# A change to a kernel

A Trainium2 kernel in raw Bass. Each change is traced through the code before it is run; then its result is given, and at the end why.

## The inputs

From the reference program:

~~~python
kernel_name = 'mk_hybrid_d1_jaxref_r8_817ec0'
~~~

The reference program's inputs, by name, type and shape:

~~~text
L0_attn_a_data: float32 [2, 512, 512]
L0_attn_a_mask: int32 [512, 512]
L0_attn_a_weight: float32 [512, 512]
L0_attn_a_bias: float32 [512]
L0_attn_b_in_proj_w: float32 [18560, 512]
L0_attn_b_conv_w: float32 [10240, 1, 4]
L0_attn_b_conv_b: float32 [10240]
L0_attn_b_dt_bias: float32 [128]
L0_attn_b_A_log: float32 [128]
L0_attn_b_D: float32 [128]
L0_attn_b_norm_w: float32 [8192]
L0_attn_b_out_proj_w: float32 [512, 8192]
L0_ffn_gate_w: int32 [512, 1792]
L0_ffn_gate_z: int32 [4, 1792]
L0_ffn_gate_s: float32 [4, 1792]
L0_ffn_up_w: int32 [512, 1792]
L0_ffn_up_z: int32 [4, 1792]
L0_ffn_up_s: float32 [4, 1792]
L0_ffn_down_w: int32 [1792, 512]
L0_ffn_down_z: int32 [14, 512]
L0_ffn_down_s: float32 [14, 512]
~~~

## The kernel

This version passes the check below. Parts that the changes do not touch are left out, as marked.

~~~python
from contextlib import ExitStack
import concourse.bass as bass
from concourse import mybir
# ... lines 4 to 10 stand in the diff
AX_X = mybir.AxisListType.X
B, S, D = 2, 512, 512
T = B * S // P
KT = D // P
# ... lines 15 to 19 left out
GU = 2 * KT * P
H, HD, NS, CS = 128, 64, 128, 128
G = 8
INNER = H * HD
CONV = INNER + 2 * G * NS
GATE_T, X_T, B_T, C_T, DT_T = 0, INNER // P, 2 * INNER // P, 2 * INNER // P + G, 2 * INNER // P + 2 * G
TAPS = 4
CPB = S // CS
HG = H // G
PAD = TAPS - 1
QG = HG // 2
PAIR = 2 * HD
JP = INNER // PAIR
K = B * JP
OFFC = CPB - 1
HALF = 4
# ... lines 36 to 42 stand in the diff
        def scope():
            inner = ExitStack()
            def sb(name, shape, dt=F32):
                return inner.enter_context(nc.sbuf_tensor(name, shape, dt))
            return inner, sb
        def banks(name):
            inner = ExitStack()
            return inner, [inner.enter_context(nc.psum_tensor(f"{name}{i}", [P, 512], F32)) for i in range(8)]
        banks_ctx, bank = banks("bank")
        ident = ctx.enter_context(nc.sbuf_tensor("ident", [P, P], F32))
        tri = ctx.enter_context(nc.sbuf_tensor("tri", [P, P], F32))
        ones = ctx.enter_context(nc.sbuf_tensor("ones", [P, P], F32))
# ... lines 55 to 87 left out
        def norm_center(wait, api, n, t):
# ... lines 89 to 91 left out
            api.tensor_scalar(n.xn[:, t % 2], n.x[:, t], n.mv[:, t, 0:1], n.rstd[:, t:t + 1],
                              ALU.subtract, ALU.mult).then_inc(n.xn_done, 1)
# ... lines 94 to 101 left out
        def norm_high(act, n, t):
            act.wait_ge(n.turned, t + 1)
            nc.scalar.activation(n.lnt[:, 0, :, t * P:(t + 1) * P],
                                 bank[4 + t % 4][:].rearrange("p (k c) -> p k c", k=KT),
                                 ACT.Copy).then_inc(n.hi_done, 1)
        def norm_low(dve, n, t):
            dve.wait_ge(n.hi_done, t + 1)
            nc.vector.tensor_tensor(n.lnt[:, 1, :, t * P:(t + 1) * P],
                                    bank[4 + t % 4][:].rearrange("p (k c) -> p k c", k=KT),
                                    n.lnt[:, 0, :, t * P:(t + 1) * P].bitcast(F32),
                                    ALU.subtract).then_inc(n.lo_done, 1)
        x_sb_ctx = ExitStack()
        xr = x_sb_ctx.enter_context(nc.sbuf_tensor("xr", [P, T, D], F32))
        ysq = x_sb_ctx.enter_context(nc.sbuf_tensor("ysq", [P, B * S], F32))
        eps_row = x_sb_ctx.enter_context(nc.sbuf_tensor("eps_row", [P, T], F32))
        class FfnTiles:
# ... lines 118 to 138 left out
            def load_gu(self, sp, p, j):
                def row(a):
                    return a[bass.ds(2 * p + j, 1)]
                sp.dma_start(self.gu_q[j][:], row(gu_w).rearrange("o p c -> p (o c)")).then_inc(self.gu_loaded[j], 16)
                sp.dma_start(self.gu_zr[j][:], row(gu_z).to_broadcast([P, GU])).then_inc(self.gu_loaded[j], 16)
                sp.dma_start(self.gu_sr[j][:], row(gu_s).to_broadcast([P, GU])).then_inc(self.gu_loaded[j], 16)
            def load_dn(self, sp, p, j):
                def row(a):
                    return a[bass.ds(2 * p + j, 1)]
                sp.dma_start(self.dn_q[:, j], row(dn_w).rearrange("o p c -> p (o c)")).then_inc(self.dn_loaded[j], 16)
                sp.dma_start(self.dn_zr[:, j], row(dn_z).to_broadcast([P, D])).then_inc(self.dn_loaded[j], 16)
                sp.dma_start(self.dn_sr[:, j], row(dn_s).to_broadcast([P, D])).then_inc(self.dn_loaded[j], 16)
        def ffn(name, tiles, dst, lead, also_load=None, also_after=None):
# ... lines 152 to 169 left out
            with nc.Block() as block:
# ... lines 171 to 186 left out
                def _(dve):
# ... lines 188 to 205 left out
                    def hidden(p, j, half):
# ... lines 207 to 212 left out
                        nc.vector.tensor_tensor(h[:, j, 1, half * TOK:(half + 1) * TOK], hf[:, half],
                                                h[:, j, 0, half * TOK:(half + 1) * TOK].bitcast(F32),
                                                ALU.subtract).then_inc(h_lo, 1)
# ... lines 216 to 257 left out
                def _(act):
                    def high_gu(p, j):
# ... lines 260 to 262 left out
                        nc.scalar.activation(gu[:, j, 0], gu_f[:], ACT.Copy).then_inc(gu_hi, 1)
                    def high_dn(p, j, first):
# ... lines 265 to 267 left out
                        nc.scalar.activation(dn[:, j, 0], dn_f[:], ACT.Copy).then_inc(dn_hi, 1)
# ... lines 269 to 294 left out
                def _(pe):
                    def body(p, last, first=False):
                        for j in range(2):
                            for half in range(2):
# ... lines 299 to 307 left out
                                for part, dst, done in ((0, g_bank, g_mm), (1, u_bank, u_mm)):
                                    for i, (k, (a, b)) in enumerate((k, ab) for k in range(KT) for ab in PASSES):
                                        c = (part * KT + k) * P
                                        mm = nc.tensor.matmul(dst[half][:], gu[:, j, b, c:c + P],
                                                              lnt[:, a, k, half * TOK:(half + 1) * TOK],
                                                              start=(i == 0), stop=(i == 3 * KT - 1))
                                    mm.then_inc(done, 1)
                        pe.wait_ge(dn_lo, 2 * p + 2)
                        for t in range(T):
# ... lines 317 to 320 left out
                            for i, (j, (a, b)) in enumerate((j, ab) for j in range(2) for ab in PASSES):
                                mm = nc.tensor.matmul(dn_bank[t % 4][:], h[:, j, a, t * P:(t + 1) * P], dn[:, j, b],
                                                      start=(i == 0), stop=(i == 5))
                            mm.then_inc(dn_mm, 1)
                    lead.tensor(pe, n)
                    body(0, False, True)
                    with pe.Fori(1, PAIRS - 1) as p:
                        body(p, False)
                    body(PAIRS - 1, True)
        NR, WR, WOR, OR = 2, 4, 2 * HALF - 1, 2 * HALF
# ... lines 331 to 344 stand in the diff
        d_col = sb("d_col", [P, JP])
        dtb_col = sb("dtb_col", [P, 1])
        m_stats = sb("m_stats", [P, T, 6])
        w_raw = sb("w_raw", [P, NR, KT * P])
        w_sb = sb("w_sb", [P, WR, 2, KT * P], F32R)
        m_w, m_stats_done = sem("m_weights_loaded"), sem("m_stats_done")
        w_loaded = [sem(f"w_loaded{j}") for j in range(NR)]
        def load_early(sp):
            sp.dma_start(cw[:], conv_w).then_inc(m_w, 16)
            sp.dma_start(cb[:], conv_b).then_inc(m_w, 16)
# ... lines 355 to 361 stand in the diff
            nc.vector.bn_stats(m_stats[:, t], xr[:, t]).then_inc(m_stats_done, 1)
        f1 = FfnTiles("f1", xr, False)
        na.lnt = f1.lnt
        scope_w, sb = scope()
        wa = sb("wa", [P, 2, KT, D], F32R)
        class Mixing:
# ... lines 368 to 371 left out
            mm, biased, res = sem("a_mm"), sem("a_biased"), sem("a_res")
            NB = D // BLK
            def sync(self, sp, tiles):
                x_tiles = x_in.rearrange("(t p) d -> p t d", p=P)
                sp.dma_start(mask_sb[:], mask_t).then_inc(self.mask_loaded, 16)
# ... lines 377 to 379 left out
                sp.dma_start(bias_sb[:], bias_a.to_broadcast([P, D])).then_inc(self.biased_in, 16)
# ... lines 381 to 383 left out
            def gpsimd(self, pool, n, low_gu):
                nc.gpsimd.memset(ident[:], 0.0).then_inc(consts_zero, 1)
# ... lines 386 to 405 left out
            def vector(self, dve, n, deq_gu):
# ... lines 407 to 425 left out
                for k in range(KT):
                    on = block_on[:, k * self.NB:(k + 1) * self.NB]
                    nc.vector.tensor_tensor(wa_raw[:, k].rearrange("p (n c) -> p n c", c=BLK),
                                            wa_raw[:, k].rearrange("p (n c) -> p n c", c=BLK),
                                            on.rearrange("p (m o) -> p m o", o=1).to_broadcast([P, self.NB, BLK]),
                                            ALU.mult).then_inc(self.masked, 1)
# ... lines 432 to 451 left out
                def feed(t):
                    dve.wait_ge(self.mm, t + 1)
# ... lines 454 to 468 left out
            def scalar(self, act, n, high_gu):
# ... lines 470 to 473 left out
                for k in range(KT):
                    act.wait_ge(self.masked, k + 1)
                    nc.scalar.activation(wa[:, 0, k], wa_raw[:, k], ACT.Copy).then_inc(self.hi, 1)
# ... lines 477 to 490 left out
            def mix(self, pe, t):
# ... lines 492 to 501 left out
                last.then_inc(self.mm, 1)
# ... lines 503 to 530 left out
        ffn("f1", f1, x_mid, Mixing(), load_early, mixer_stats)
        scope_w.close()
        f1.scope.close()
        acc = xr
        scope_s, sb = scope()
# ... lines 536 to 542 stand in the diff
        ARG = psum.enter_context(nc.psum_tensor("arg", [P, 2, S], F32))
        XT = psum.enter_context(nc.psum_tensor("xt", [P, S], F32))
        ST = psum.enter_context(nc.psum_tensor("st", [P, S], F32))
        YT = psum.enter_context(nc.psum_tensor("yt", [P, S], F32))
        xc = sb("xc", [P, 3, S])
        sz = sb("sz", [P, 3, S])
# ... lines 549 to 556 stand in the diff
        x_dec = sb("x_dec", [P, OFFC * PAIR])
        state = sb("state", [P, OFFC, PAIR])
        y = sb("y", [P, 2, S])
        scope_p, sbp = scope()
# ... lines 561 to 566 stand in the diff
        dt_h = sbp("dt_h", [P, B * S])
        a_dt = sbp("a_dt", [P, B, CPB * H])
        cum = sbp("cum", [P, T, CS])
# ... lines 570 to 577 stand in the diff
        wo_raw = sb("wo_raw", [P, 2, D])
        wo = sb("wo", [P, WOR, 2, D], F32R)
        ygs = sb("ygs", [P, OR, 2, S], F32R)
        scope_s.close()
        early.close()
        f2 = FfnTiles("f2", acc, True)
        e_x = sem("e_x_loaded")
# ... lines 585 to 608 stand in the diff
        yg_done, yg_hi, yg_lo = sem("yg_done"), sem("yg_hi"), sem("yg_lo")
        out_mm, acc_done = sem("out_mm"), sem("acc_done")
        NG = K // QG
        def need(eng, s, n):
            if n > 0:
                eng.wait_ge(s, n)
        def batch(k):
            return k // JP
        def pair(k):
            return k % JP
        def group(n):
            return n % G
        def bc_units(k):
            n, q = k // QG + 1, k % QG
# ... lines 623 to 632 left out
        RINGED = {}
# ... lines 634 to 656 left out
        RING_AT = sorted(RINGED, key=RINGED.get)
        def ring_bank(banked):
            return RING[RINGED[banked] % 3]
        def w_tile(unit):
            kind, i = unit
            if kind in "bc":
                return (B_T if kind == "b" else C_T) + group(i)
            return (X_T if kind == "x" else GATE_T) + pair(i)
        def unit_batch(unit):
            kind, i = unit
            return i // G if kind in "bc" else batch(i)
        def wo_of(k):
            return [k - 2] if 2 <= k <= K + 1 else []
        with nc.Block() as block:
            @block.sync
            def _(sp):
                def load_units(k):
                    for unit in units_of(k):
                        u = UNIT[unit]
                        if u < NR:
                            continue
                        sp.wait_ge(w_lo, u - NR + 1)
# ... lines 679 to 689 stand in the diff
                                 .rearrange("(o h) t -> o h t", o=1).to_broadcast([P, 2, OFFC * CS]))\
                        .then_inc(e_loaded[k % 2], 16)
# ... lines 692 to 707 stand in the diff
                    if k + 1 < K:
                        load_args(k + 1)
                    if k >= 1:
                        load_out(k - 1)
                sp.wait_ge(prj_mm, NU)
                f2.load_gu(sp, 0, 0)
                sp.dma_start(f2.x_end[:], x_mid.rearrange("(t p) d -> p t d", p=P)).then_inc(e_x, 16)
            @block.tensor
            def _(pe):
                def ring_free(banked):
                    at = RINGED[banked] - 3
                    if at < 0:
                        return
                    kind, i = RING_AT[at]
                    if kind in ("x", "b", "c"):
                        pe.wait_ge(conv_done, CONVED[kind, i] + 1)
                    elif kind == "z":
# ... lines 725 to 729 left out
                    else:
                        pe.wait_ge(acc_done, CPB * i[0] + i[1] + 1)
                def project(unit):
# ... lines 733 to 735 left out
                    for i, (k, (wp, xp)) in enumerate((k, ab) for k in range(KT) for ab in PASSES):
                        mm = nc.tensor.matmul(dst[:], w_sb[:, u % WR, wp, k * P:(k + 1) * P],
                                              lnt[:, xp, k, b * S:(b + 1) * S],
                                              start=(i == 0), stop=(i == 3 * KT - 1))
                    mm.then_inc(prj_mm, 1)
                def gram(n):
# ... lines 742 to 744 left out
                    for c in range(CPB):
                        mm = nc.tensor.matmul(dst[:, c * CS:(c + 1) * CS], bc[:, n % 2, 0, c * CS:(c + 1) * CS],
                                              bc[:, n % 2, 1, c * CS:(c + 1) * CS], start=True, stop=True)
                    mm.then_inc(gram_mm, 1)
                    ring_free(("btok", n))
                    dst = ring_bank(("btok", n))
                    for c in range(OFFC):
# ... lines 752 to 766 stand in the diff
                        pe.wait_ge(decq_done, B)
                    need(pe, xdec_done, k)
                    need(pe, xdt_done, k)
                    for c in range(CPB):
                        mm = nc.tensor.transpose(XT[:, c * CS:(c + 1) * CS], xc[:, k % 3, c * CS:(c + 1) * CS],
                                                 ident[:])
                    mm.then_inc(xt_mm, 1)
                def states(k):
                    pe.wait_ge(xdec_done, k + 1)
                    pe.wait_ge(btok_done, k // QG + 1)
                    if k == 0:
                        pe.wait_ge(last_done, B)
                    need(pe, st_done, k)
                    for c in range(OFFC):
                        mm = nc.tensor.matmul(ST[:, c * PAIR:(c + 1) * PAIR],
                                              b_tok[:, k // QG % 2, c * NS:(c + 1) * NS],
                                              x_dec[:, c * PAIR:(c + 1) * PAIR], start=True, stop=True)
                    mm.then_inc(st_mm, 1)
                def outputs(k):
                    pe.wait_ge(em_done, k + 1)
# ... lines 787 to 790 left out
                    for c in range(CPB):
                        for h in range(2):
                            at = (2 * c + h) * HD
                            mm = nc.tensor.matmul(YT[h * HD:(h + 1) * HD, c * CS:(c + 1) * CS],
# ... lines 795 to 798 left out
                        for h in range(2):
                            mm = nc.tensor.matmul(YT[h * HD:(h + 1) * HD, c * CS:(c + 1) * CS],
# ... lines 801 to 803 left out
                    mm.then_inc(yt_mm, 1)
                def project_out(i, t):
# ... lines 806 to 809 left out
                    for m, (j, (yp, wp)) in enumerate((j, ab) for j in range(HALF * i, HALF * (i + 1))
                                                      for ab in PASSES):
                        mm = nc.tensor.matmul(dst[:], ygs[:, j % OR, yp, t * P:(t + 1) * P], wo[:, j % WOR, wp],
                                              start=(m == 0), stop=(m == 3 * HALF - 1))
                    mm.then_inc(out_mm, 1)
                def turn_norm(t):
# ... lines 816 to 818 left out
                    for k in range(KT):
                        mm = nc.tensor.transpose(LN_BANK[t][:, k * P:(k + 1) * P], m_xn[:, t % 4, k * P:(k + 1) * P],
                                                 ident[:])
                    mm.then_inc(m_turned, 1)
                def project_dt(b):
                    pe.wait_ge(m_lo, 4 * b + 4)
                    pe.wait_ge(wdt_lo, 1)
                    for i, (k, (wp, xp)) in enumerate((k, ab) for k in range(KT) for ab in PASSES):
                        mm = nc.tensor.matmul(ARG[:, b], wdt[:, wp, k * P:(k + 1) * P], lnt[:, xp, k, b * S:(b + 1) * S],
                                              start=(i == 0), stop=(i == 3 * KT - 1))
                    mm.then_inc(dt_mm, 1)
                def turn_dt():
                    pe.wait_ge(dt_done, 1)
                    for b in range(B):
                        for c in range(CPB):
                            at = b * S + c * CS
                            mm = nc.tensor.transpose((XT, ST)[b][:, c * H:(c + 1) * H], dt_h[:, at:at + CS], ident[:])
                        mm.then_inc(dtt_mm, 1)
                def cumulate():
                    for b in range(B):
                        pe.wait_ge(adt_done, b + 1)
                        for c in range(CPB):
# ... lines 841 to 846 stand in the diff
                    for b in range(B):
                        nc.tensor.matmul((ST, YT)[b][:], ones[:],
                                         pre[:, b * S:(b + 1) * S],
                                         start=True, stop=True).then_inc(last_mm, 1)
                def turn_dec():
                    pe.wait_ge(dec_done, 1)
                    for b in range(B):
                        need(pe, decq_done, b)
                        for c in range(CPB):
                            at = b * S + c * CS
                            mm = nc.tensor.transpose(XT[:, c * H:(c + 1) * H], dec_h[:, at:at + CS],
                                                     ident[:])
                        mm.then_inc(dect_mm, 1)
# ... lines 860 to 866 left out
                project(("c", 0))
                project(("x", 0))
                turn_dt()
# ... lines 870 to 875 stand in the diff
                for k in range(STEPS):
                    if 0 < k < K - 1:
                        project(("x", k + 1))
# ... lines 879 to 885 stand in the diff
                    if k + 1 < K:
                        project(("z", k + 1))
                    if k < K:
# ... lines 889 to 894 left out
            def _(act):
                def w_high(unit):
                    u = UNIT[unit]
                    act.wait_ge(w_loaded[u % NR], 16 * (u // NR + 1))
                    need(act, prj_mm, u - WR + 1)
                    nc.scalar.activation(w_sb[:, u % WR, 0], w_raw[:, u % NR], ACT.Copy).then_inc(w_hi, 1)
                def tap(unit):
                    kind, i = unit
# ... lines 903 to 907 left out
                    else:
                        need(act, ce_done, QG * (i - 1))
                        dst = bc[:, i % 2, "bc".index(kind)]
                    nc.scalar.activation(dst, ring_bank(unit)[:], ACT.Identity, bias=cb[:, tile:tile + 1],
                                         scale=cw[:, tile, PAD:PAD + 1]).then_inc(tap_done, 1)
# ... lines 913 to 915 left out
                def activate_z(k):
                    act.wait_ge(prj_mm, UNIT["z", k] + 1)
                    need(act, yg_lo, k - 2)
                    nc.scalar.activation(sz[:, k % 3], ring_bank(("z", k))[:], ACT.Silu).then_inc(silu_z, 1)
                def activate_bc(n):
                    act.wait_ge(conv_done, CONVED["c", n] + 1)
                    part = bc[:, n % 2].rearrange("p i t -> p (i t)")
                    nc.scalar.activation(part, part, ACT.Silu).then_inc(silu_bc, 1)
                def copy_btok(n):
                    act.wait_ge(btok_mm, n + 1)
                    need(act, st_mm, QG * (n - 1))
# ... lines 927 to 937 stand in the diff
                def y_high(k):
                    act.wait_ge(yg_done, k + 1)
                    if k >= OR:
                        act.wait_ge(out_mm, CPB * ((k - OR) // HALF + 1))
                    nc.scalar.activation(ygs[:, k % OR, 0], sz[:, k % 3], ACT.Copy).then_inc(yg_hi, 1)
                def wo_high(j):
                    act.wait_ge(wo_loaded[j % 2], 16 * (j // 2 + 1))
                    if j >= WOR:
                        act.wait_ge(out_mm, CPB * ((j - WOR) // HALF + 1))
                    nc.scalar.activation(wo[:, j % WOR, 0], wo_raw[:, j % 2], ACT.Copy).then_inc(wo_hi, 1)
                def norm_high(t):
# ... lines 949 to 959 stand in the diff
                        w_high(("c", 0))
                act.wait_ge(a_in, 16)
                nc.scalar.activation(a_neg[:], a_neg[:], ACT.Exp).then_inc(softplus, 1)
                w_high(("x", 0))
                act.wait_ge(pre_done, B + 1)
# ... lines 965 to 970 stand in the diff
                w_high(("x", 1))
                tap(("x", 0))
                for b in range(B):
# ... lines 974 to 988 stand in the diff
                activate_bc(0)
                activate_x(0)
# ... lines 991 to 997 stand in the diff
                    for unit in ahead[0:1]:
                        w_high(unit)
                    for j in wo_of(k):
                        wo_high(j)
                    if 0 < k < K - 1:
# ... lines 1003 to 1005 left out
                    if k < K:
# ... lines 1007 to 1009 left out
                    if 1 <= k <= K:
                        y_high(k - 1)
                        square(k - 1)
                    if k + 1 < K:
# ... lines 1014 to 1022 left out
            def _(dve):
                def conv(unit):
                    kind, i = unit
# ... lines 1026 to 1037 left out
                def mask_gram(n):
                    dve.wait_ge(gram_mm, n + 1)
                    nc.vector.tensor_tensor(
# ... lines 1041 to 1043 left out
                        ALU.mult).then_inc(gt_done, 1)
                def by_head(a, n):
                    return a.rearrange("p c (h o) -> p (c h) o", o=1).to_broadcast([P, n, HD])
                def scale_x(k):
                    dve.wait_ge(xt_mm, k + 1)
                    if k == 0:
                        dve.wait_ge(adt_done, 2 * B)
                        dve.wait_ge(decq_done, B)
                    need(dve, st_mm, k)
                    nc.vector.tensor_tensor(x_dec[:].rearrange("p (m q) -> p m q", q=HD),
                                            XT[:, 0:OFFC * PAIR].rearrange("p (m q) -> p m q", q=HD),
                                            by_head(dec_q[:, k, 0:OFFC], 2 * OFFC), ALU.mult)\
                        .then_inc(xdec_done, 1)
                    need(dve, yt_mm, k)
                    nc.vector.tensor_tensor(x_dt[:].rearrange("p (m q) -> p m q", q=HD),
                                            XT[:].rearrange("p (m q) -> p m q", q=HD),
                                            by_head(dt_q[:, k], 2 * CPB), ALU.mult).then_inc(xdt_done, 1)
                def carry(k):
                    dve.wait_ge(st_mm, k + 1)
                    if k == 0:
                        dve.wait_ge(last_done, B)
                    need(dve, yt_mm, k)
                    nc.vector.tensor_copy(state[:, 0], ST[:, 0:PAIR]).then_inc(st_part, 1)
                    for c in range(1, OFFC):
                        dve.wait_ge(st_part, (2 * OFFC - 2) * k + 2 * c - 1)
                        for h in range(2):
                            at = 2 * pair(k) + h
                            last = c == OFFC - 1 and h == 1
# ... lines 1072 to 1078 stand in the diff
                def decay_c(k):
                    dve.wait_ge(e_loaded[k % 2], 16 * (k // 2 + 1))
                    dve.wait_ge(silu_bc, k // QG + 1)
                    c_off = bc[:, k // QG % 2, 1, CS:S]
                    nc.vector.tensor_tensor(ce[:, k % 2], ce[:, k % 2],
                                            c_off.rearrange("p (o t) -> p o t", o=1)
                                            .to_broadcast([P, 2, OFFC * CS]), ALU.mult).then_inc(ce_done, 1)
                def mask_em(k):
                    dve.wait_ge(exp_done, k + 1)
                    dve.wait_ge(gt_done, k // QG + 1)
                    need(dve, yt_mm, k)
                    nc.vector.tensor_tensor(
                        em[:], ARG[:],
                        gt[:, k // QG % 2].rearrange("p (o t) -> p o t", o=1).to_broadcast([P, 2, S]),
                        ALU.mult).then_inc(em_done, 1)
                def gate(k):
                    j = pair(k)
                    dve.wait_ge(yt_mm, k + 1)
                    need(dve, ysq_done, k - 1)
                    nc.vector.scalar_tensor_tensor(out=y[:, k % 2], in0=xc[:, k % 3], scalar=d_col[:, j:j + 1],
                                                   in1=YT[:], op0=ALU.mult, op1=ALU.add).then_inc(y_done, 1)
                    dve.wait_ge(y_done, k + 1)
                    dve.wait_ge(silu_z, k + 1)
                    nc.vector.scalar_tensor_tensor(out=sz[:, k % 3], in0=y[:, k % 2],
                                                   scalar=nw[:, j:j + 1], in1=sz[:, k % 3],
                                                   op0=ALU.mult, op1=ALU.mult).then_inc(yg_done, 1)
                def y_low(k):
                    dve.wait_ge(yg_hi, k + 1)
                    nc.vector.tensor_tensor(ygs[:, k % OR, 1], sz[:, k % 3], ygs[:, k % OR, 0].bitcast(F32), ALU.subtract).then_inc(yg_lo, 1)
                def accumulate(i, t):
                    at = batch(HALF * i) * CPB + t
                    dve.wait_ge(out_mm, CPB * i + t + 1)
                    if i > 0:
                        dve.wait_ge(acc_done, CPB * (i - 1) + t + 1)
                    if HALF * i % JP == 0:
                        nc.vector.tensor_copy(acc[:, at], ring_bank(("out", (i, t)))[:]).then_inc(acc_done, 1)
# ... lines 1115 to 1117 left out
                def norm_low(t):
                    dve.wait_ge(m_hi, t + 1)
                    nc.vector.tensor_tensor(lnt[:, 1, :, t * P:(t + 1) * P],
                                            LN_BANK[t][:].rearrange("p (k c) -> p k c", k=KT),
                                            lnt[:, 0, :, t * P:(t + 1) * P].bitcast(F32), ALU.subtract).then_inc(m_lo, 1)
# ... lines 1123 to 1130 left out
                for t in range(T):
                    if t >= 4:
                        dve.wait_ge(m_turned, t - 3)
                    nc.vector.tensor_scalar(m_xn[:, t % 4], xr[:, t], m_mv[:, t, 0:1], m_rstd[:, t:t + 1],
                                            ALU.subtract, ALU.mult).then_inc(m_xn_done, 1)
# ... lines 1136 to 1143 left out
                dve.wait_ge(pre_done, B)
# ... lines 1145 to 1150 left out
                for b in range(B):
                    dve.wait_ge(dtt_mm, b + 1)
                    nc.vector.scalar_tensor_tensor(
                        out=a_dt[:, b].rearrange("p (c h) -> p c h", h=H),
                        in0=(XT, ST)[b][:].rearrange("p (c h) -> p c h", h=H), scalar=-1.0,
                        in1=a_neg[:].rearrange("p (o h) -> p o h", o=1).to_broadcast([P, CPB, H]),
                        op0=ALU.mult, op1=ALU.mult).then_inc(adt_done, 1)
                for b in range(B):
                    nc.vector.tensor_copy(dt_q[:, b * JP:(b + 1) * JP],
                                          (XT, ST)[b][:].rearrange("p (c j h) -> p j c h", c=CPB, h=2)).then_inc(adt_done, 1)
                conv(("c", 0))
                dve.wait_ge(cum_done, B)
# ... lines 1163 to 1173 stand in the diff
                    nc.vector.tensor_copy(dec_q[:, b * JP:(b + 1) * JP],
                                          XT[:].rearrange("p (c j h) -> p j c h", c=CPB, h=2)).then_inc(decq_done, 1)
                for k in range(STEPS + 1):
                    if 2 <= k <= K + 1:
# ... lines 1178 to 1180 left out
                    if k < K:
                        decay_c(k)
                    if k + 1 < K:
                        conv(("x", k + 1))
                    if k < K:
# ... lines 1186 to 1188 left out
                    if 1 <= k <= K:
                        gate(k - 1)
                    if k < K:
# ... lines 1192 to 1196 left out
            def _(pool):
                def w_low(unit):
                    u = UNIT[unit]
                    pool.wait_ge(w_hi, u + 1)
                    nc.gpsimd.tensor_tensor(w_sb[:, u % WR, 1], w_raw[:, u % NR], w_sb[:, u % WR, 0].bitcast(F32),
                                            ALU.subtract).then_inc(w_lo, 1)
                def wo_low(j):
# ... lines 1204 to 1209 stand in the diff
                    need(pool, ysq_done, k)
                    if pair(k) == 0:
# ... lines 1212 to 1228 stand in the diff
                w_low(("x", 1))
                pool.wait_ge(cum_exp, 1)
                pool.wait_ge(dt_done, 1)
# ... lines 1232 to 1238 stand in the diff
                for k in range(STEPS):
                    ahead = units_of(k + 1)
                    for unit in ahead[0:1]:
                        w_low(unit)
                    for j in wo_of(k):
# ... lines 1244 to 1249 stand in the diff
                        w_low(unit)
        psum.close()
        banks_ctx, bank = banks("bank_e")
        class Ending:
# ... lines 1254 to 1266 left out
            def vector(self, dve, n, deq_gu):
# ... lines 1268 to 1275 left out
                def feed(t):
                    nc.vector.scalar_tensor_tensor(out=acc[:, t], in0=acc[:, t], scalar=eps_row[:, t:t + 1],
                                                   in1=f2.x_end[:, t], op0=ALU.mult, op1=ALU.add).then_inc(self.done, 1)
# ... lines 1279 to 1300 left out
            def tensor(self, pe, n):
                for t in range(T):
                    mm = nc.tensor.matmul(bank[0][:, t:t + 1], ysq[:, t * P:(t + 1) * P], ones[:, 0:1],
                                          start=True, stop=True)
                mm.then_inc(self.ssq_mm, 1)
# ... lines 1306 to 1315 left out
def kernel(**inputs):
# ... lines 1317 to 1330 left out
    arrays = {
# ... lines 1332 to 1335 left out
        "w_in": tiles(get("attn_b_in_proj_w").T, P),
        "conv_w": np.ascontiguousarray(get("attn_b_conv_w").reshape(CONV // P, P, TAPS).transpose(1, 0, 2)),
        "conv_b": np.ascontiguousarray(get("attn_b_conv_b").reshape(CONV // P, P).T),
        "dt_bias": get("attn_b_dt_bias").reshape(1, H),
        "a_log": get("attn_b_A_log").reshape(1, H),
        "d_res": np.ascontiguousarray(np.repeat(get("attn_b_D"), HD).reshape(INNER // P, P).T),
        "norm_w": np.ascontiguousarray(get("attn_b_norm_w").reshape(INNER // P, P).T),
        "w_out": np.ascontiguousarray(get("attn_b_out_proj_w").T).reshape(INNER // P, P, D),
        "gu_w": np.concatenate([tiles(get("ffn_gate_w"), P), tiles(get("ffn_up_w"), P)], axis=2),
        "gu_z": np.concatenate([groups(get("ffn_gate_z"), P), groups(get("ffn_up_z"), P)], axis=1),
        "gu_s": np.concatenate([groups(get("ffn_gate_s"), P), groups(get("ffn_up_s"), P)], axis=1),
        "dn_w": get("ffn_down_w").reshape(IT, P, D),
        "dn_z": get("ffn_down_z"),
        "dn_s": get("ffn_down_s"),
    }
    nc = bacc.Bacc("TRN2", target_bir_lowering=False, num_devices=1)
    args = {n: nc.dram_tensor(n, a.shape, mybir.dt.from_np(a.dtype), kind="ExternalInput").ap()
# ... lines 1353 to 1360 stand in the diff
~~~

## The check

Each version is built for the chip and then run in the instruction-level simulator with its race detector on. The run must end, and the outputs must be finite and agree with the reference within bounds. A version can fail by a data race, a semaphore race, a deadlock, NaN or inf, wrong values, a read of memory that it has not written, or a refusal by the build. The simulator fills memory that was never written with NaN and refuses most reads of bytes that still belong to an earlier tile.

## Change 1, to the kernel above

~~~diff
--- before.py
+++ after.py
@@ -4,7 +4,6 @@
 P = 128
 F32 = mybir.dt.float32
 F32R = mybir.dt.float32r
-BF16 = mybir.dt.bfloat16
 I32 = mybir.dt.int32
 ALU = mybir.AluOpType
 ACT = mybir.ActivationFunctionType
@@ -36,7 +35,7 @@
 TPS = CPB // HALF
 PASSES = ((0, 0), (0, 1), (1, 0))
 def build(nc, x_in, mask_t, wa_t, bias_a, w_in, conv_w, conv_b, dt_bias, a_log, d_res, norm_w, w_out,
-          gu_w, gu_z, gu_s, dn_w, dn_z, dn_s, x_mid, e_t, a_parts, out):
+          gu_w, gu_z, gu_s, dn_w, dn_z, dn_s, x_mid, e_t, a_t, out):
     with ExitStack() as ctx:
         def sem(name):
             return ctx.enter_context(nc.semaphore(name))
@@ -331,14 +330,13 @@
         scope_a, sb = scope()
         na = Norm("na", sb, xr)
         blocks = sb("blocks", [P, P])
-        mask_sb = sb("mask_sb", [P, KT, D], I32)
         wa_raw = sb("wa_raw", [P, KT, D])
         bias_sb = sb("bias_sb", [P, D])
         rowsum = sb("rowsum", [P, KT * (D // BLK)])
         block_on = sb("block_on", [P, KT * (D // BLK)])
+        mask_sb = sb("mask_sb", [P, KT, D], I32)
         scope_a.close()
         early, sb = scope()
-        wdt_raw = sb("wdt_raw", [P, KT * P])
         cw = sb("cw", [P, CONV // P, TAPS])
         cb = sb("cb", [P, CONV // P])
         nw = sb("nw", [P, JP])
@@ -355,7 +353,6 @@
             sp.dma_start(nw[:], norm_w).then_inc(m_w, 16)
             sp.dma_start(d_col[:], d_res).then_inc(m_w, 16)
             sp.dma_start(dtb_col[:], dt_bias.rearrange("o h -> h o")).then_inc(m_w, 16)
-            sp.dma_start(wdt_raw[:], w_in[DT_T]).then_inc(m_w, 16)
             sp.dma_start(w_raw[:, 0], w_in[B_T]).then_inc(w_loaded[0], 16)
             sp.dma_start(w_raw[:, 1], w_in[C_T]).then_inc(w_loaded[1], 16)
         def mixer_stats(t):
@@ -536,7 +533,8 @@
         lnt = sb("m_lnt", [P, 2, KT, T * P], F32R)
         dt_q = sb("dt_q", [P, K, CPB, 2])
         dec_q = sb("dec_q", [P, K, CPB, 2])
-        e_last = sb("e_last", [P, T, H])
+        a_q = sb("a_q", [P, K, CPB, 2])
+        e_last = sb("e_last", [P, B * (OFFC - 1), H])
         banks_ctx.close()
         psum = ExitStack()
         RING = [psum.enter_context(nc.psum_tensor(f"ring{i}", [P, 512], F32)) for i in range(3)]
@@ -549,8 +547,7 @@
         bc = sb("bc", [P, 2, 2, S])
         gt = sb("gt", [P, 2, S])
         b_tok = sb("b_tok", [P, 2, OFFC * NS])
-        a_left = sb("a_left", [P, 2, 2, S], BF16)
-        a_right = sb("a_right", [P, 2, 2, S], BF16)
+        a_row = sb("a_row", [P, 2, 2, S])
         ce = sb("ce", [P, 2, 2, OFFC * CS])
         em = sb("em", [P, 2, S])
         x_dt = sb("x_dt", [P, S])
@@ -561,6 +558,7 @@
         m_mv = sbp("m_mv", [P, T, 2])
         m_rstd = sbp("m_rstd", [P, T])
         m_xn = sbp("m_xn", [P, 4, D])
+        wdt_raw = sbp("wdt_raw", [P, KT * P])
         wdt = sbp("wdt", [P, 2, KT * P], F32R)
         pre = sbp("pre", [P, B * S])
         low = sbp("low", [P, B * S])
@@ -570,8 +568,6 @@
         diff = sbp("diff", [P, T, CS])
         dec_h = sbp("dec_h", [P, B * S])
         e_cum = sbp("e_cum", [P, B * S])
-        rest = sbp("rest", [P, B * S])
-        parts = sbp("parts", [P, 3, B * S], BF16)
         e_end = sbp("e_end", [P, T])
         a_neg = sbp("a_neg", [P, H])
         scope_p.close()
@@ -585,24 +581,24 @@
         LN_BANK = [XT, ST, YT] + RING + [XT, ST]
         m_root = sem("m_root")
         m_xn_done, m_turned, m_hi, m_lo = sem("m_xn_done"), sem("m_turned"), sem("m_hi"), sem("m_lo")
-        a_in, wdt_hi, wdt_lo = sem("a_log_loaded"), sem("wdt_hi"), sem("wdt_lo")
+        a_in, wdt_loaded, wdt_hi, wdt_lo = sem("a_log_loaded"), sem("wdt_loaded"), sem("wdt_hi"), sem("wdt_lo")
         dt_mm, pre_done = sem("dt_mm"), sem("pre_done")
         softplus, dt_done, dtt_mm = sem("softplus"), sem("dt_done"), sem("dtt_mm")
         adt_done, cum_mm, cum_done = sem("adt_done"), sem("cum_mm"), sem("cum_done")
         diff_done, cum_exp, dec_done = sem("diff_done"), sem("cum_exp"), sem("dec_done")
         dect_mm, decq_done = sem("dect_mm"), sem("decq_done")
         diag_done, last_mm, last_done = sem("diag_done"), sem("last_mm"), sem("last_done")
-        parts_done, rest_done = sem("parts_done"), sem("rest_done")
+        cumt_mm, aq_done = sem("cumt_mm"), sem("aq_done")
         scratch_stored = sem("scratch_stored")
         wo_loaded = [sem(f"wo_loaded{j}") for j in range(2)]
         a_loaded = [sem(f"a_loaded{j}") for j in range(2)]
         e_loaded = [sem(f"e_loaded{j}") for j in range(2)]
-        a_zero, a_ones = sem("a_zero"), sem("a_ones")
         w_hi, w_lo, wo_hi, wo_lo = sem("w_hi"), sem("w_lo"), sem("wo_hi"), sem("wo_lo")
         prj_mm, tap_done, conv_part, conv_done = sem("prj_mm"), sem("tap_done"), sem("conv_part"), sem("conv_done")
         silu_x, silu_z, silu_bc = sem("silu_x"), sem("silu_z"), sem("silu_bc")
         gram_mm, btok_mm, gt_done, btok_done = sem("gram_mm"), sem("btok_mm"), sem("gt_done"), sem("btok_done")
-        arg_mm, arg_clamped, exp_done, em_done = sem("arg_mm"), sem("arg_clamped"), sem("exp_done"), sem("em_done")
+        arg_first, arg_second = sem("arg_first"), sem("arg_second")
+        exp_done, em_done = sem("exp_done"), sem("em_done")
         xt_mm, xdt_done, xdec_done = sem("xt_mm"), sem("xdt_done"), sem("xdec_done")
         st_mm, st_part, st_done, ce_done = sem("st_mm"), sem("st_part"), sem("st_done"), sem("ce_done")
         yt_mm, y_done, y2_done, ysq_done = sem("yt_mm"), sem("y_done"), sem("y2_done"), sem("ysq_done")
@@ -679,11 +675,9 @@
                         sp.dma_start(w_raw[:, u % NR], w_in[w_tile(unit)]).then_inc(w_loaded[u % NR], 16)
                 def load_args(k):
                     b, h = batch(k), 2 * pair(k)
-                    sp.wait_ge(a_ones, 4)
-                    need(sp, arg_mm, k - 1)
-                    sp.dma_start(a_right[0:3, k % 2], a_parts[0:3, h:h + 2, b * S:(b + 1) * S])\
-                        .then_inc(a_loaded[k % 2], 16)
-                    sp.dma_start(a_left[32:35, k % 2], a_parts[0:3, h:h + 2, b * S:(b + 1) * S])\
+                    need(sp, exp_done, k - 1)
+                    sp.dma_start(a_row[:, k % 2], a_t[h:h + 2, b * S:(b + 1) * S]
+                                 .rearrange("(o h) t -> o h t", o=1).to_broadcast([P, 2, S]))\
                         .then_inc(a_loaded[k % 2], 16)
                     need(sp, yt_mm, k - 1)
                     sp.dma_start(ce[:, k % 2], e_t[h:h + 2, b * S + CS:(b + 1) * S]
@@ -692,16 +686,15 @@
                 def load_out(j):
                     need(sp, wo_lo, j - 1)
                     sp.dma_start(wo_raw[:, j % 2], w_out[pair(j)]).then_inc(wo_loaded[j % 2], 16)
+                sp.dma_start(wdt_raw[:], w_in[DT_T]).then_inc(wdt_loaded, 16)
                 sp.dma_start(a_neg[:], a_log.to_broadcast([P, H])).then_inc(a_in, 16)
                 load_units(-1)
                 load_units(0)
-                for i in range(3):
-                    if i == 2:
-                        sp.wait_ge(cum_exp, 3)
-                        sp.dma_start(e_t, e_cum[:]).then_inc(scratch_stored, 16)
-                    sp.wait_ge(parts_done, i + 1)
-                    sp.dma_start(a_parts[i], parts[:, i]).then_inc(scratch_stored, 16)
-                sp.wait_ge(scratch_stored, 16 * 4)
+                sp.wait_ge(cum_done, B)
+                sp.dma_start(a_t, cum[:].rearrange("p c l -> p (c l)")).then_inc(scratch_stored, 16)
+                sp.wait_ge(cum_exp, 2)
+                sp.dma_start(e_t, e_cum[:]).then_inc(scratch_stored, 16)
+                sp.wait_ge(scratch_stored, 16 * 2)
                 load_args(0)
                 for k in range(K + 1):
                     load_units(k + 1)
@@ -752,15 +745,6 @@
                         mm = nc.tensor.transpose(dst[:, c * CS:(c + 1) * CS], bc[:, n % 2, 0, c * CS:(c + 1) * CS],
                                                  ident[:])
                     mm.then_inc(btok_mm, 1)
-                def arguments(k):
-                    pe.wait_ge(a_loaded[k % 2], 32 * (k // 2 + 1))
-                    need(pe, em_done, k)
-                    for h in range(2):
-                        for c in range(CPB):
-                            mm = nc.tensor.matmul(ARG[:, h, c * CS:(c + 1) * CS],
-                                                  a_left[:, k % 2, h, c * CS:(c + 1) * CS],
-                                                  a_right[:, k % 2, h, c * CS:(c + 1) * CS], start=True, stop=True)
-                    mm.then_inc(arg_mm, 1)
                 def turn_x(k):
                     pe.wait_ge(silu_x, k + 1)
                     if k == 0:
@@ -841,6 +825,12 @@
                             mm = nc.tensor.matmul(ARG[:, b, c * CS:(c + 1) * CS], a_dt[:, b, c * H:(c + 1) * H], tri[:],
                                                   start=True, stop=True)
                         mm.then_inc(cum_mm, 1)
+                def turn_cum():
+                    pe.wait_ge(cum_done, B)
+                    for b in range(B):
+                        for c in range(CPB):
+                            mm = nc.tensor.transpose(ARG[:, b, c * H:(c + 1) * H], cum[:, b * CPB + c], ident[:])
+                        mm.then_inc(cumt_mm, 1)
                 def spread_last():
                     pe.wait_ge(diag_done, 1)
                     pe.wait_ge(adt_done, 2 * B)
@@ -870,6 +860,7 @@
                 project(("z", 0))
                 cumulate()
                 project(("x", 1))
+                turn_cum()
                 gram(0)
                 spread_last()
                 turn_dec()
@@ -879,7 +870,6 @@
                     if 1 <= k <= K:
                         outputs(k - 1)
                     if k < K:
-                        arguments(k)
                         turn_x(k)
                     for n in gram_in(k):
                         gram(n)
@@ -927,11 +917,18 @@
                     nc.scalar.activation(b_tok[:, n % 2], ring_bank(("btok", n))[:, 0:OFFC * NS], ACT.Copy)\
                         .then_inc(btok_done, 1)
                 def exponent(k):
-                    act.wait_ge(arg_mm, k + 1)
-                    part = ARG[:].rearrange("p h t -> p (h t)")
-                    nc.scalar.activation(part, part, ACT.Relu, scale=-1.0).then_inc(arg_clamped, 1)
-                    act.wait_ge(arg_clamped, k + 1)
-                    nc.scalar.activation(part, part, ACT.Exp, scale=-1.0).then_inc(exp_done, 1)
+                    act.wait_ge(a_loaded[k % 2], 16 * (k // 2 + 1))
+                    if k == 0:
+                        act.wait_ge(aq_done, B)
+                    need(act, em_done, k)
+                    for c in range(CPB):
+                        nc.scalar.activation(a_row[:, k % 2, 0, c * CS:(c + 1) * CS],
+                                             a_row[:, k % 2, 0, c * CS:(c + 1) * CS], ACT.Relu,
+                                             bias=a_q[:, k, c, 0:1], scale=-1.0).then_inc(arg_first, 1)
+                    act.wait_ge(arg_first, CPB * (k + 1))
+                    nc.scalar.activation(ARG[:, 0], a_row[:, k % 2, 0], ACT.Exp, scale=-1.0)
+                    act.wait_ge(arg_second, CPB * (k + 1))
+                    nc.scalar.activation(ARG[:, 1], a_row[:, k % 2, 1], ACT.Exp).then_inc(exp_done, 1)
                 def square(k):
                     act.wait_ge(yg_done, k + 1)
                     nc.scalar.activation(y[:, k % 2], y[:, k % 2], ACT.Square).then_inc(y2_done, 1)
@@ -949,11 +946,11 @@
                     act.wait_ge(m_turned, t + 1)
                     nc.scalar.activation(lnt[:, 0, :, t * P:(t + 1) * P],
                                          LN_BANK[t][:].rearrange("p (k c) -> p k c", k=KT), ACT.Copy).then_inc(m_hi, 1)
-                act.wait_ge(m_w, 96)
-                nc.scalar.activation(wdt[:, 0], wdt_raw[:], ACT.Copy).then_inc(wdt_hi, 1)
                 act.wait_ge(m_stats_done, 2 * T + 1)
                 nc.scalar.activation(m_rstd[:], m_rstd[:], ACT.Sqrt).then_inc(m_root, 1)
                 w_high(("b", 0))
+                act.wait_ge(wdt_loaded, 16)
+                nc.scalar.activation(wdt[:, 0], wdt_raw[:], ACT.Copy).then_inc(wdt_hi, 1)
                 for t in range(T):
                     norm_high(t)
                     if t == 1:
@@ -965,6 +962,7 @@
                 nc.scalar.activation(low[:], low[:], ACT.Exp).then_inc(softplus, 1)
                 act.wait_ge(softplus, 2)
                 nc.scalar.activation(low[:], low[:], ACT.Ln, bias=1.0).then_inc(softplus, 1)
+                act.wait_ge(m_w, 16 * 5)
                 tap(("b", 0))
                 w_high(("z", 0))
                 tap(("c", 0))
@@ -974,15 +972,10 @@
                     act.wait_ge(cum_mm, b + 1)
                     nc.scalar.activation(cum[:, b * CPB:(b + 1) * CPB].rearrange("p c l -> p (c l)"), ARG[:, b], ACT.Copy)                        .then_inc(cum_done, 1)
                 act.wait_ge(cum_done, B)
-                nc.scalar.activation(parts[:, 0], cum[:].rearrange("p c l -> p (c l)"), ACT.Copy).then_inc(parts_done, 1)
                 nc.scalar.activation(e_end[:], cum[:, :, CS - 1], ACT.Exp).then_inc(cum_exp, 1)
+                nc.scalar.activation(e_cum[:], cum[:].rearrange("p c l -> p (c l)"), ACT.Exp).then_inc(cum_exp, 1)
                 act.wait_ge(diff_done, 1)
                 nc.scalar.activation(diff[:], diff[:], ACT.Exp).then_inc(cum_exp, 1)
-                act.wait_ge(rest_done, 1)
-                nc.scalar.activation(parts[:, 1], rest[:], ACT.Copy).then_inc(parts_done, 1)
-                nc.scalar.activation(e_cum[:], cum[:].rearrange("p c l -> p (c l)"), ACT.Exp).then_inc(cum_exp, 1)
-                act.wait_ge(rest_done, 2)
-                nc.scalar.activation(parts[:, 2], rest[:], ACT.Copy).then_inc(parts_done, 1)
                 tap(("x", 1))
                 w_high(("z", 1))
                 activate_z(0)
@@ -991,7 +984,8 @@
                 copy_btok(0)
                 for b in range(B):
                     act.wait_ge(last_mm, b + 1)
-                    nc.scalar.activation(e_last[:, b * CPB:(b + 1) * CPB].rearrange("p c h -> p (c h)"), (ST, YT)[b][:],
+                    nc.scalar.activation(e_last[:, b * (OFFC - 1):(b + 1) * (OFFC - 1)].rearrange("p c h -> p (c h)"),
+                                         (ST, YT)[b][:, H:OFFC * H],
                                          ACT.Copy).then_inc(last_done, 1)
                 for k in range(STEPS):
                     ahead = units_of(k + 1)
@@ -1072,7 +1066,7 @@
                             nc.vector.scalar_tensor_tensor(
                                 out=state[:, c, h * HD:(h + 1) * HD],
                                 in0=state[:, c - 1, h * HD:(h + 1) * HD],
-                                scalar=e_last[:, batch(k) * CPB + c, at:at + 1],
+                                scalar=e_last[:, batch(k) * (OFFC - 1) + c - 1, at:at + 1],
                                 in1=ST[:, c * PAIR + h * HD:c * PAIR + (h + 1) * HD],
                                 op0=ALU.mult, op1=ALU.add)\
                                 .then_inc(st_done if last else st_part, 1)
@@ -1163,11 +1157,10 @@
                 nc.vector.tensor_tensor(diff[:], cum[:, :, CS - 1:CS].to_broadcast([P, T, CS]), cum[:],
                                         ALU.subtract).then_inc(diff_done, 1)
                 conv(("x", 0))
-                dve.wait_ge(parts_done, 1)
-                nc.vector.tensor_tensor(rest[:], cum[:].rearrange("p c l -> p (c l)"), parts[:, 0], ALU.subtract)                    .then_inc(rest_done, 1)
-                dve.wait_ge(parts_done, 2)
-                dve.wait_ge(rest_done, 1)
-                nc.vector.tensor_tensor(rest[:], rest[:], parts[:, 1], ALU.subtract).then_inc(rest_done, 1)
+                for b in range(B):
+                    dve.wait_ge(cumt_mm, b + 1)
+                    nc.vector.tensor_copy(a_q[:, b * JP:(b + 1) * JP],
+                                          ARG[:, b].rearrange("p (c j h) -> p j c h", c=CPB, h=2)).then_inc(aq_done, 1)
                 mask_gram(0)
                 for b in range(B):
                     dve.wait_ge(dect_mm, b + 1)
@@ -1204,6 +1197,14 @@
                     pool.wait_ge(wo_hi, j + 1)
                     nc.gpsimd.tensor_tensor(wo[:, j % WOR, 1], wo_raw[:, j % 2], wo[:, j % WOR, 0].bitcast(F32),
                                             ALU.subtract).then_inc(wo_lo, 1)
+                def clamp_second(k):
+                    pool.wait_ge(a_loaded[k % 2], 16 * (k // 2 + 1))
+                    if k == 0:
+                        pool.wait_ge(aq_done, B)
+                    for c in range(CPB):
+                        nc.gpsimd.tensor_scalar(a_row[:, k % 2, 1, c * CS:(c + 1) * CS],
+                                                a_row[:, k % 2, 1, c * CS:(c + 1) * CS],
+                                                a_q[:, k, c, 1:2], 0.0, ALU.subtract, ALU.min).then_inc(arg_second, 1)
                 def sum_squares(k):
                     part = ysq[:, batch(k) * S:(batch(k) + 1) * S]
                     pool.wait_ge(y2_done, k + 1)
@@ -1212,17 +1213,9 @@
                         nc.gpsimd.tensor_copy(part, y[:, k % 2]).then_inc(ysq_done, 1)
                     else:
                         nc.gpsimd.tensor_tensor(part, part, y[:, k % 2], ALU.add).then_inc(ysq_done, 1)
-                nc.gpsimd.memset(a_left[:].bitcast(F32), 0.0).then_inc(a_zero, 1)
-                nc.gpsimd.memset(a_right[:].bitcast(F32), 0.0).then_inc(a_zero, 1)
-                pool.wait_ge(a_zero, 2)
-                for j in range(2):
-                    nc.gpsimd.memset(a_left[0:3, j], 1.0).then_inc(a_ones, 1)
-                    pool.wait_ge(a_ones, 2 * j + 1)
-                    nc.gpsimd.memset(a_right[32:35, j], -1.0).then_inc(a_ones, 1)
-                    pool.wait_ge(a_ones, 2 * j + 2)
+                w_low(("b", 0))
                 pool.wait_ge(wdt_hi, 1)
                 nc.gpsimd.tensor_tensor(wdt[:, 1], wdt_raw[:], wdt[:, 0].bitcast(F32), ALU.subtract).then_inc(wdt_lo, 1)
-                w_low(("b", 0))
                 w_low(("c", 0))
                 w_low(("x", 0))
                 w_low(("z", 0))
@@ -1232,7 +1225,7 @@
                 nc.gpsimd.tensor_tensor(pre[:].rearrange("p (c h) -> p c h", h=H), ident[:].rearrange("p (o h) -> p o h", o=1).to_broadcast([P, T, H]),
                                         e_end[:].rearrange("p (c o) -> p c o", o=1).to_broadcast([P, T, H]),
                                         ALU.mult).then_inc(diag_done, 1)
-                pool.wait_ge(cum_exp, 2)
+                pool.wait_ge(cum_exp, 3)
                 nc.gpsimd.tensor_tensor(dec_h[:], diff[:].rearrange("p c l -> p (c l)"), dt_h[:], ALU.mult)\
                     .then_inc(dec_done, 1)
                 w_low(("z", 1))
@@ -1244,6 +1237,8 @@
                         wo_low(j)
                     for unit in ahead[1:2]:
                         w_low(unit)
+                    if k < K:
+                        clamp_second(k)
                     if 1 <= k <= K:
                         sum_squares(k - 1)
                     for unit in ahead[2:]:
@@ -1353,8 +1348,8 @@
             for n, a in arrays.items()}
     x_mid = nc.dram_tensor("x_mid", (B * S, D), F32, kind="Internal").ap()
     e_t = nc.dram_tensor("e_t", (H, B * S), F32, kind="Internal").ap()
-    a_parts = nc.dram_tensor("a_parts", (3, H, B * S), BF16, kind="Internal").ap()
+    a_t = nc.dram_tensor("a_t", (H, B * S), F32, kind="Internal").ap()
     out = nc.dram_tensor("out", (B * S, D), F32, kind="ExternalOutput").ap()
-    build(nc, **args, x_mid=x_mid, e_t=e_t, a_parts=a_parts, out=out)
+    build(nc, **args, x_mid=x_mid, e_t=e_t, a_t=a_t, out=out)
     r = run_bass_kernel_spmd(nc, [arrays], core_ids=[0])
     return r.results[0]["out"].reshape(B, S, D)
~~~

### Trace

1. Hunks in order.
- BF16 goes, and `build` takes `a_t` for `a_parts`.
- `mask_sb` moves last in scope_a; `wdt_raw` leaves `early`, with its load in `load_early`.
- `a_q` is added and `e_last` shrinks to B*(OFFC-1).
- `a_row` replaces `a_left`/`a_right`.
- `wdt_raw` enters scope_p; `rest` and `parts` leave.
- Semaphores change: `wdt_loaded`, `cumt_mm`, `aq_done`, `arg_first`, `arg_second` arrive; `parts_done`, `rest_done`, `a_zero`, `a_ones`, `arg_mm`, `arg_clamped` leave.
- SP: `load_args` and the scratch stores change.
- PE: `arguments` goes, `turn_cum` comes.
- ACT: `exponent`, the order of the `wdt` copy, the `m_w` wait, `cum_exp` order and the `e_last` copy change.
- DVE: `carry` index; `rest` becomes the `a_q` copies.
- Pool: `clamp_second`, the memsets go, `w_low(("b", 0))` comes before the wdt low part, and the wait becomes `cum_exp` 3.

2. Space, in bytes per partition. `a_q` is 128*4*2*4 = 4096. `e_last` goes from 8*128*4 = 4096 to 2048, and `early` loses 2048. `a_row` is 2*2*512*4 = 8192, as `a_left` plus `a_right` were (4096 each). Net change before scope_p is 0. scope_p sums to 47744, below the 65536 of `wo_raw` (4096), `wo` (28672) and `ygs` (32768) that share its base. The peak does not grow.

3. Does scope_a, with `mask_sb` last, still fit below `f1`? `early` is now 1280+320+256+256+4+192+8192+16384 = 26884, before padding. The printed scope_a parts are 512+8192+2048+8192 = 18944, plus `rowsum` and `block_on`, plus Norm. Two xn rows of D are 4096 and the statistics a few hundred. That leaves a couple of KiB; Norm's allocations and BLK are left out, so no fault is shown.

4. Early f2 loads: `f2.load_gu(sp, 0, 0)` and `f2.x_end` follow `sp.wait_ge(prj_mm, NU)`. Everything after `wdt_raw` in `early` shifts down by 2048, so `dt_q` starts near 59684 instead of 61732 from the base of `early`, and `nw`, `d_col` move down too. Do the early f2 bytes reach the live `dt_q`, or `nw`/`d_col`? The order inside FfnTiles is left out, so this stays unsettled.

5. Scope_p against its later overlay. `cum` is at 30816 to 34912 and `ygs` slot 0 at 32768 to 36864. `y_high(0)` waits `yg_done`, which follows `exponent(0)`. That one waits `a_loaded[0]`, issued after `sp.wait_ge(scratch_stored, 16 * 2)`, so the `a_t` and `e_t` reads have landed. `turn_cum` reads end before `aq_done` 2. `wdt_raw` (8288 to 10336) lies under `wo` slots 0 and 1; Pool's read precedes `wdt_lo`, then `dt_mm`, far before `wo_high(1)` at step 3.

6. Scratch stores. `cum_done` reaches B=2 after both ACT copies, and SP waits on it. `cum_exp`: e_end gives 1, e_cum 2, diff 3, all on ACT, whose queue is strict FIFO in the Trainium skill's PSUM page. Pool's `cum_exp` 1 covers e_end, SP's 2 covers e_cum, Pool's 3 covers diff. The two DMAs share a semaphore, but the wait is the full total of 32. Counts agree.

7. ARG hand-over. `turn_cum` waits `cum_done` 2, so ACT has read both ARG banks. PE writes ARG[:, 0], a whole bank of 512 fp32, then ARG[:, 1]. DVE reads bank b after `cumt_mm` b+1, so PE on bank 1 and DVE on bank 0 stay apart. ACT first writes ARG at k=0 after `aq_done` 2. At k=1 it waits `em_done` 1, and at k=127 `em_done` 127. `mask_em(k)` reads after `exp_done` k+1. The first Exp has no increment, but the second follows it in ACT's queue and carries `exp_done`.

8. `a_row` slots. k=0 and k=1 need nothing; k=2 overwrites slot 0 after `exp_done` 1, when both of exponent(0)'s halves have been read. k=127 waits `exp_done` 126. `a_loaded[k % 2]` rises by 16 a load, and both readers use 16*(k//2+1): 16, 16, 32, up to 1024. Consecutive loads of a slot are separated by `exp_done`, so no two share a count.
ACT updates head 0 in four disjoint 128-column pieces and waits `arg_first` 4(k+1). Pool updates head 1, and ACT waits `arg_second` 4(k+1) before the second Exp.

9. Values. `cum` is [head, chunk, time]. Its transpose puts time on partitions and head on columns; `p (c j h) -> p j c h` gives [128, 64, 4, 2], matching `a_q[:, b*64:(b+1)*64]`. Head 0: Relu(a_q - a_row), then Exp of the negative, is exp(min(0, cum_l - cum_s)). Head 1: subtract then min 0, then Exp, is the same. Partitions are s, as in the gram's B-by-C layout. Pool's operands are all SBUF, fp32 with one [P,1] scalar and one immediate, so rule "no PSUM on GpSimd" is kept.

10. `e_last`. OFFC=3, so c is 1 or 2. The copy takes columns H to 3H, chunks 1 and 2, 256 wide, into rows 2b and 2b+1. `carry` reads batch*2 + c - 1. For batch 1, c=2 it is row 3, the last. Correct.

11. Deadlock. ACT exponent(k) waits for Pool's `clamp_second(k)`, which comes after `w_low` of ahead[0:1], `wo_low` and `w_low` of ahead[1:2]. The first two have their ACT halves ahead of exponent in the loop. Where ACT does `w_high` of ahead[1] falls in left-out lines; no cycle is shown. `sum_squares(k - 1)` comes after the clamp on Pool, as `square(k-1)` comes after the `if k < K` part on ACT. At the start, Pool's `w_low(("b", 0))` before wdt matches ACT's new order of w_high b, then wdt. SP issues the `wdt_raw` load first, with no wait. The chain dec_done, cum_exp 3, diff_done, cum_done 2 contains no wait on `turn_cum`. `aq_done` comes on DVE before `mask_gram(0)`, and PE issues `turn_cum` before `gram(0)`. No loop.

12. `m_w`. Five loads remain (cw, cb, nw, d_col, dtb_col), total 80, and `act.wait_ge(m_w, 16 * 5)` is before the first `tap`. That covers cw and cb; nw and d_col follow through `tap_done` and conv. What of `dtb_col`? Formerly ACT's wait for 96 came before `wdt_hi`, hence before `dt_mm`. Now `pre` is probably formed before ACT reaches the `m_w` wait. The reader of `dtb_col` and any wait of its own are in left-out lines. The Trainium skill's DMA page says completion on one queue is not FIFO. The load was issued in the previous block, however, and the wait may be there. This is the sharpest open risk, not a shown fault.

13. Weighing. Every printed count, slot and bank agrees, and the space nets to zero. The riskiest new access is ACT's write of ARG against DVE's reads, closed by `act.wait_ge(aq_done, B)` and `need(act, em_done, k)`. Open are the `dtb_col` order (a possible data race) and the f2 overlay. The forecast is a pass, with a data race as the alternative.

Verdict before the run: it passes the check (chance of passing: 64 in 100).

### Result

The version passed the check. It also gave the right result on a Trainium2 chip.

## Why change 1 passed

A near version produced NaN or inf:

~~~text
NonfiniteError: dt.float32@a_row_set+512:[[2048, 128], [1, 128]]_acted has 148 nonfinite elements, 0.9033203125%
~~~

From that version to this one (the hunks that bear on the fault; 4 others are left out):

~~~diff
--- before.py
+++ after.py
@@ -919,12 +920,14 @@
                     act.wait_ge(a_loaded[k % 2], 16 * (k // 2 + 1))
                     if k == 0:
-                        act.wait_ge(negq_done, B)
+                        act.wait_ge(aq_done, B)
                     need(act, em_done, k)
-                    for h in range(2):
-                        for c in range(CPB):
-                            e = nc.scalar.activation(ARG[:, h, c * CS:(c + 1) * CS],
-                                                     a_row[:, k % 2, h, c * CS:(c + 1) * CS], ACT.Exp,
-                                                     bias=neg_q[:, k, c, h:h + 1])
-                    e.then_inc(exp_done, 1)
+                    for c in range(CPB):
+                        nc.scalar.activation(a_row[:, k % 2, 0, c * CS:(c + 1) * CS],
+                                             a_row[:, k % 2, 0, c * CS:(c + 1) * CS], ACT.Relu,
+                                             bias=a_q[:, k, c, 0:1], scale=-1.0).then_inc(arg_first, 1)
+                    act.wait_ge(arg_first, CPB * (k + 1))
+                    nc.scalar.activation(ARG[:, 0], a_row[:, k % 2, 0], ACT.Exp, scale=-1.0)
+                    act.wait_ge(arg_second, CPB * (k + 1))
+                    nc.scalar.activation(ARG[:, 1], a_row[:, k % 2, 1], ACT.Exp).then_inc(exp_done, 1)
                 def square(k):
                     act.wait_ge(yg_done, k + 1)
@@ -1079,8 +1082,8 @@
                     dve.wait_ge(gt_done, k // QG + 1)
                     need(dve, yt_mm, k)
-                    nc.vector.scalar_tensor_tensor(
-                        out=em[:], in0=ARG[:], scalar=1.0,
-                        in1=gt[:, k // QG % 2].rearrange("p (o t) -> p o t", o=1).to_broadcast([P, 2, S]),
-                        op0=ALU.min, op1=ALU.mult).then_inc(em_done, 1)
+                    nc.vector.tensor_tensor(
+                        em[:], ARG[:],
+                        gt[:, k // QG % 2].rearrange("p (o t) -> p o t", o=1).to_broadcast([P, 2, S]),
+                        ALU.mult).then_inc(em_done, 1)
                 def gate(k):
                     j = pair(k)
@@ -1196,4 +1198,12 @@
                     nc.gpsimd.tensor_tensor(wo[:, j % WOR, 1], wo_raw[:, j % 2], wo[:, j % WOR, 0].bitcast(F32),
                                             ALU.subtract).then_inc(wo_lo, 1)
+                def clamp_second(k):
+                    pool.wait_ge(a_loaded[k % 2], 16 * (k // 2 + 1))
+                    if k == 0:
+                        pool.wait_ge(aq_done, B)
+                    for c in range(CPB):
+                        nc.gpsimd.tensor_scalar(a_row[:, k % 2, 1, c * CS:(c + 1) * CS],
+                                                a_row[:, k % 2, 1, c * CS:(c + 1) * CS],
+                                                a_q[:, k, c, 1:2], 0.0, ALU.subtract, ALU.min).then_inc(arg_second, 1)
                 def sum_squares(k):
                     part = ysq[:, batch(k) * S:(batch(k) + 1) * S]
@@ -1228,4 +1238,6 @@
                     for unit in ahead[1:2]:
                         w_low(unit)
+                    if k < K:
+                        clamp_second(k)
                     if 1 <= k <= K:
                         sum_squares(k - 1)
~~~

The easiest place to break is the exponential's argument. Columns earlier than a partition's own time make `cum_l - cum_s` positive, because `cum` sums products scaled by `-1.0`. An fp32 Exp of a large positive argument overflows, although the gram mask discards those entries later.

The passing version bounds both heads before Exp. Head 0 uses `ACT.Relu` with `bias=a_q[:, k, c, 0:1], scale=-1.0`, then `ACT.Exp, scale=-1.0`. Head 1 uses `ALU.subtract, ALU.min` with 0.0 in `clamp_second`, and ACT waits for `arg_second`. The kernel before the change also clamped first, with `ACT.Relu, scale=-1.0` on `ARG`.

The near version applied Exp directly with `bias=neg_q[:, k, c, h:h + 1]` and clamped afterwards in `mask_em` with `op0=ALU.min`. The message names `a_row` at offset 512 with 128 by 128 elements: slot 0, head 1, chunk 0. Its 148 nonfinite values are 0.903% of 16384. The rule comes from the message: a nonfinite activation result is refused even if a later `min` would bound it. Overflow as its source is read from the code. Whether the near version gives right values on a chip is not run.

The trace in hindsight. The forecast was right. Step 9 decided it on values: it derived `exp(min(0, cum_l - cum_s))` for both heads, but did not ask whether Exp could overflow without the clamp. Steps 7 and 8 closed the ordering.

Step 3 is false: it used 8192 for `w_raw`; with NR = 2 it is 4096, so `early` is 22788, not "26884". Then 18944 + 4096 = 23040 already exceeds it by 252, so "leaves a couple of KiB" fails; the overlap into `f1` rests on left-out lines. Step 4's "near 59684 instead of 61732" inherits this: unpadded, 55556 and 57604. Step 5's "under `wo` slots 0 and 1" is false: 8288 to 10336 lies in slot 1 only.

Steps 3, 4, 11 and 12 rested on left-out lines; the pass settles `dtb_col` and the f2 overlay for the checker.

To carry over. When a masked exponential is rearranged, check that its argument is bounded before Exp on every element, including those masked later, since the checker refuses a nonfinite intermediate that a following `min` would hide.
